# A change to a kernel

A Trainium2 kernel in Tile for eight cores. Each change is traced through the code before it is run; then its result is given, and at the end why.

## The inputs

From the reference program:

~~~python
kernel_name = 'mk_vit_tower_cls_d1_tok_img1024_r4_28602a'
~~~

The reference program's inputs, by name, type and shape, before any split over the cores:

~~~text
x: bfloat16 [8, 512, 256, 4]
cls_tok: bfloat16 [1, 1, 256]
L0_tok_weight: bfloat16 [256, 4]
L0_tok_weighted_sum: bfloat16 [256, 256]
L0_attn_WQ: bfloat16 [256, 256]
L0_attn_WK: bfloat16 [256, 256]
L0_attn_WV: bfloat16 [256, 256]
L0_attn_WO: bfloat16 [256, 256]
L0_ffn_router_w: bfloat16 [256, 8]
L0_ffn_router_b: bfloat16 [8]
L0_ffn_w1: bfloat16 [8, 256, 64]
L0_ffn_w2: bfloat16 [8, 64, 1024]
L0_ffn_lin2_w: bfloat16 [1024, 256]
L0_ffn_lin2_b: bfloat16 [256]
~~~

## The kernel

This version passes the check below.

~~~python
from concourse import bass, mybir
from concourse.libnrt import ArmIdentity, PhysicalAddress
from concourse.kernels.custom_comms.operand import get_peer_info
F32 = mybir.dt.float32
BF = mybir.dt.bfloat16
FH = mybir.dt.float16
ALU = mybir.AluOpType
ACTF = mybir.ActivationFunctionType
AX = mybir.AxisListType
ET = mybir.EngineType
HPB = [4, 2, 1, 1]
PRIO = (
    (0, 20, 30, 40),
    10,
    (25, 35, 50, 60),
    (100, 110, 120, 45, 48),
    (200, 200, 200, 0, 200),
    (200, 200, 200, 45, 200),
)
def input_shard_spec():
    return {"x": (("core_a", "core_b", "hbm"), None, None, None)}
class Plan:
    TICK = 3413.0
    def __init__(self):
        self.ops = []
        self.lastw = {}
        self.readers = {}
        self.avail = {}
        self.ps_class = {}
        self.ps_users = {}
    def psum(self, key, cls):
        self.ps_class[key] = cls
        self.ps_users[key] = set()
    def op(self, eng, fn, r=(), w=(), prio=0, after=(), tbl=None, tag=None):
        engs = dict(eng) if isinstance(eng, dict) else {eng[0]: eng[1]}
        i = len(self.ops)
        deps = set(after)
        rdy = 0
        for k in r:
            deps.update(self.lastw.get(k, ()))
            rdy = max(rdy, self.avail.get(k, 0))
        for k in w:
            deps.update(self.lastw.get(k, ()))
            deps.update(self.readers.get(k, ()))
        for k in r:
            self.readers.setdefault(k, []).append(i)
        for k in w:
            self.lastw[k] = [i]
            self.readers[k] = []
        ps = [k.split("/")[0] for k in (*r, *w) if k.split("/")[0] in self.ps_class]
        for k in ps:
            self.ps_users[k].add(i)
        self.ops.append(
            dict(i=i, engs=engs, fn=fn, deps=deps, prio=prio, rdy=rdy, ps=set(ps), tbl=tbl, tag=tag or (w[0] if w else ""))
        )
        return i
    @staticmethod
    def hop(a, b):
        if a == b:
            return 0 if a == "E" else 125 if a == "V" else 60
        if a == "E":
            return 195
        if b == "E":
            return 165
        return 120
    def pe_time(self, st, pieces):
        t = st
        for n, cols, rows, par in pieces:
            for _ in range(n // par):
                k = int(t // self.TICK)
                while self.pe_tick < k:
                    full = self.pe_cols >= 3060
                    self.pe_run = self.pe_run + 1 if full else 0
                    self.pe_cols = 0
                    self.pe_tick += 1
                clk = 1.2 if self.pe_run == 0 else 2.4 if self.pe_run == 1 else 1.95
                t += max(25.0, cols / clk + 2)
                self.pe_cols += cols * rows / 128 * par
        return t
    def run(self, slots, emit=True):
        free = dict(slots)
        t_eng, done, where, alloc = {}, {}, {}, set()
        pending = sorted(self.ops, key=lambda o: (o["prio"], o["i"]))
        left = {k: len(v) for k, v in self.ps_users.items()}
        release = {c: [0] * n for c, n in slots.items()}
        order = []
        self.pe_tick, self.pe_run, self.pe_cols = 0, 0, 0
        table = None
        mode = None
        ndep = {o["i"]: len(o["deps"]) for o in pending}
        users = {}
        for o in pending:
            for d in o["deps"]:
                users.setdefault(d, []).append(o["i"])
        byid = {o["i"]: o for o in self.ops}
        ready = [o for o in pending if ndep[o["i"]] == 0]
        nleft = len(pending)
        while nleft:
            best = None
            for o in ready:
                new = [k for k in o["ps"] if k not in alloc]
                if any(free[self.ps_class[k]] <= 0 for k in new):
                    continue
                cand = None
                for e, d in o["engs"].items():
                    st = max(t_eng.get(e, 0), o["rdy"])
                    for dd in o["deps"]:
                        st = max(st, done[dd] + self.hop(where[dd], e))
                    for k in new:
                        st = max(st, min(release[self.ps_class[k]]))
                    dur = 0 if e == "E" else d + (1283 if o["tbl"] and table not in (None, o["tbl"]) else 0)
                    if cand is None or st + dur < cand[0] + cand[3]:
                        cand = (st, e, d, dur)
                key = (cand[0], o["prio"], o["i"])
                if best is None or key < best[0]:
                    best = (key, cand, o, new)
            assert best is not None, "planner deadlock"
            _, (st, e, d, dur), o, new = best
            for k in new:
                c = self.ps_class[k]
                alloc.add(k)
                free[c] -= 1
                release[c].remove(min(release[c]))
            if e == "E":
                m = d[0][2]
                if mode is not None and m != mode:
                    st += 108
                mode = m
                end = self.pe_time(st, d)
            else:
                end = st + dur
                if o["tbl"]:
                    table = o["tbl"]
            t_eng[e] = end
            done[o["i"]] = end
            where[o["i"]] = e
            ready.remove(o)
            nleft -= 1
            for u in users.get(o["i"], ()):
                ndep[u] -= 1
                if ndep[u] == 0:
                    ready.append(byid[u])
            order.append((st, len(order), e, end, o))
            for k in o["ps"]:
                left[k] -= 1
                if left[k] == 0:
                    c = self.ps_class[k]
                    free[c] += 1
                    release[c].append(end + 150)
        self.end = max(done.values())
        order.sort(key=lambda x: (x[0], x[1]))
        self.log = [(st, end, e, o["tag"]) for st, _, e, end, o in order]
        if emit:
            for st, _, e, end, o in order:
                o["fn"](e) if len(o["engs"]) > 1 else o["fn"]()
def kernel(tc, ins, outs):
    nc = tc.nc
    out = outs[0]
    ins = {k: v[tuple(slice(None) for _ in v.shape)] for k, v in ins.items()}
    GRP = [list(range(8))]
    pool = tc.sbuf_pool(name="const", bufs=1)
    ps_s = tc.psum_pool(name="ps_s", bufs=2)
    ps_pv = tc.psum_pool(name="ps_pv", bufs=1)
    ps_w = tc.psum_pool(name="ps_w", bufs=3)
    with pool as pool, ps_s as ps_s, ps_pv as ps_pv, ps_w as ps_w:
        body(tc, nc, ins, out, pool, ps_s, ps_pv, ps_w, GRP)
def body(tc, nc, ins, out, pool, ps_s, ps_pv, ps_w, GRP):
    P = Plan()
    T = {}
    def sb(name, shape, dt):
        if name not in T:
            T[name] = pool.tile(shape, dt, name=name)
        return T[name]
    def ps(key, cls, shape, dt):
        P.psum(key, cls)
        pl = {"s": ps_s, "pv": ps_pv, "w": ps_w}[cls]
        def get():
            if key not in T:
                T[key] = pl.tile(shape, dt, name=key.replace(".", "_"), tag=cls)
            return T[key]
        return get
    def load(name, src, shape, eng, t):
        tl = sb(name, shape, BF)
        eng.dma_start(out=tl[:], in_=src)
        P.avail[name] = t
        return tl
    kp = lambda a: a.rearrange("(k p) n -> p k n", p=128)
    xf = ins["x"].rearrange("b h i d -> (b h) (i d)")
    wt = load("wt", ins["L0_tok_weight"].rearrange("(k p) d -> p k d", p=128), [128, 2, 4], nc.scalar, 3500)
    xs = [None] * 4
    xs[0] = load("x0", xf[0:128, :], [128, 1024], nc.sync, 4200)
    ws = load("ws", kp(ins["L0_tok_weighted_sum"]), [128, 2, 256], nc.scalar, 4000)
    wq = load("wq", kp(ins["L0_attn_WQ"]), [128, 2, 256], nc.scalar, 5200)
    wk = load("wk", kp(ins["L0_attn_WK"]), [128, 2, 256], nc.sync, 5200)
    wv = load("wv", kp(ins["L0_attn_WV"]), [128, 2, 256], nc.sync, 5700)
    xs[1] = load("x1", xf[128:256, :], [128, 1024], nc.sync, 6500)
    cls = load("cls", ins["cls_tok"].rearrange("a b c -> (a b) c").to_broadcast([16, 256]), [16, 256], nc.sync, 6600)
    xs[2] = load("x2", xf[256:384, :], [128, 1024], nc.sync, 7300)
    xs[3] = load("x3", xf[384:512, :], [128, 1024], nc.sync, 8000)
    wo = load("wo", kp(ins["L0_attn_WO"]), [128, 2, 256], nc.sync, 9000)
    rw = load("rw", kp(ins["L0_ffn_router_w"]), [128, 2, 8], nc.sync, 9500)
    rb = load("rb", ins["L0_ffn_router_b"].unsqueeze(0).to_broadcast([128, 8]), [128, 8], nc.sync, 9600)
    w1 = sb("w1", [128, 2, 8, 64], BF)
    for k in range(2):
        nc.sync.dma_start(
            out=w1[:, k], in_=ins["L0_ffn_w1"][:, 128 * k : 128 * k + 128, :].rearrange("e p r -> p e r")
        )
    P.avail["w1"] = 10500
    b2 = load("b2", ins["L0_ffn_lin2_b"].unsqueeze(0).to_broadcast([128, 256]), [128, 256], nc.sync, 11000)
    w2 = load("w2", kp(ins["L0_ffn_w2"].rearrange("e r f -> (e r) f")), [128, 4, 1024], nc.sync, 13500)
    l2 = load("l2", kp(ins["L0_ffn_lin2_w"]), [128, 8, 256], nc.sync, 14500)
    recvs = [pool.tile([128, 8, 256], BF, name=f"recv{j}") for j in range(4)]
    V, S, G, E = "V", "S", "G", "E"
    cp = lambda e, o, i: nc.scalar.copy(o, i) if e == S else nc.vector.tensor_copy(o, i)
    idb = sb("idb", [128, 128], BF)
    idh = sb("idh", [128, 128], FH)
    mhalf = sb("mhalf", [128, 1], F32)
    hm = sb("hm", [128, 2, 16], F32)
    km = sb("km", [128, 2], F32)
    vm = sb("vm", [16, 16, 17], F32)
    P.op((G, 135), lambda: nc.gpsimd.memset(idb[:], 1.0), w=["idb"], prio=-10)
    P.op(
        (G, 238),
        lambda: nc.gpsimd.affine_select(
            idb[:], idb[:], pattern=[[-1, 128]], compare_op=ALU.is_equal, fill=0.0, base=0, channel_multiplier=1
        ),
        w=["idb"], prio=-10,
    )
    dg = sb("dg", [128, 2, 4, 128], BF)
    wm = sb("wm", [128, 512], BF)
    P.op((V, 200), lambda: nc.vector.memset(wm[:], 0.0), w=["wm"], prio=-11)
    gw = ps("wmp", "pv", [128, 512], F32)
    for i in range(8):
        P.op((E, [(1, 512, 128, 1)]), lambda: nc.tensor.matmul(gw()[:], wm[:, 0:128], wm[:], start=True, stop=True), r=["wm"], w=["wmp"], prio=-5)
    for oh in range(2):
        P.op(
            (V, 600),
            lambda oh=oh: nc.vector.tensor_tensor(
                out=dg[:, oh],
                in0=idb[:].unsqueeze(1).to_broadcast([128, 4, 128]),
                in1=wt[:, oh, :].unsqueeze(2).to_broadcast([128, 4, 128]),
                op=ALU.mult,
            ),
            r=["idb", "wt"], w=[f"dg/{oh}"], prio=-10,
        )
    P.op((G, 230), lambda: nc.gpsimd.tensor_copy(idh[:], idb[:]), r=["idb"], w=["idh"], prio=-9)
    P.op((G, 60), lambda: nc.gpsimd.memset(mhalf[:], -0.5), w=["mhalf"], prio=-9)
    P.op((G, 60), lambda: nc.gpsimd.memset(hm[:], 1.0), w=["hm"], prio=-9)
    P.op(
        (G, 165),
        lambda: nc.gpsimd.affine_select(
            hm[:], hm[:], pattern=[[128, 2], [-16, 16]], compare_op=ALU.is_ge, fill=0.0, base=0, channel_multiplier=1
        ),
        w=["hm"], prio=-9,
    )
    P.op(
        (G, 165),
        lambda: nc.gpsimd.affine_select(
            hm[:], hm[:], pattern=[[-128, 2], [16, 16]], compare_op=ALU.is_ge, fill=0.0, base=15,
            channel_multiplier=-1,
        ),
        w=["hm"], prio=-9,
    )
    P.op(
        (V, 77),
        lambda: nc.vector.tensor_reduce(
            km[:], hm[:, 0, 0:8].rearrange("p (a b) -> p b a", b=2), axis=AX.X, op=ALU.add
        ),
        r=["hm"], w=["km"], prio=-8,
    )
    P.op((G, 255), lambda: nc.gpsimd.memset(vm[:], 1.0), w=["vm"], prio=-8)
    P.op(
        (G, 463),
        lambda: nc.gpsimd.affine_select(
            vm[:], vm[:], pattern=[[-1, 16], [0, 17]], compare_op=ALU.is_equal, fill=0.0, base=0, channel_multiplier=1
        ),
        w=["vm"], prio=-8,
    )
    vaug = []
    for j in range(4):
        v = sb(f"va{j}", [128, 16, 17], FH)
        P.op((G, 71), lambda v=v: nc.gpsimd.memset(v[:, :, 16:17], 1.0), w=[f"va{j}/1"], prio=-8)
        vaug.append(v)
    wc = [sb(f"wc{ih}", [128, 4, 256], FH) for ih in range(2)]
    for ih in range(2):
        g = ps(f"wcp{ih}", "s", [128, 2, 512], F32)
        for oh in range(2):
            P.op(
                (E, [(1, 512, 128, 1)]),
                lambda g=g, ih=ih, oh=oh: nc.tensor.matmul(
                    g()[:, oh], ws[:, oh, 128 * ih : 128 * ih + 128], dg[:, oh], start=True, stop=True
                ),
                r=["ws", f"dg/{oh}"], w=[f"wcp{ih}/{oh}"], prio=-7,
            )
            P.op(
                {V: 600, S: 480},
                lambda e, g=g, ih=ih, oh=oh: cp(
                    e, wc[ih][:, :, 128 * oh : 128 * oh + 128], g()[:, oh].rearrange("p (d o) -> p d o", d=4)
                ),
                r=[f"wcp{ih}/{oh}"], w=[f"wc{ih}/{oh}"], prio=-7,
            )
    def layernorm(tag, h, hk, n, dst, dk, pr):
        st, mv, ve, rs = (sb(f"{q}_{tag}", [128, k], F32) for q, k in (("st", 6), ("mv", 2), ("ve", 1), ("rs", 1)))
        P.op((V, 333), lambda: nc.vector.bn_stats(st[:n], h()), r=[hk], w=[f"st_{tag}"], prio=pr)
        P.op((V, 75), lambda: nc.vector.bn_aggr(mv[:n], st[:n]), r=[f"st_{tag}"], w=[f"mv_{tag}"], prio=pr)
        P.op((V, 69), lambda: nc.vector.tensor_scalar_add(ve[:n], mv[:n, 1:2], 1e-5), r=[f"mv_{tag}"], w=[f"ve_{tag}"], prio=pr)
        P.op(
            (G, 505),
            lambda: nc.gpsimd.tensor_tensor(out=rs[:n], in0=ve[:n], in1=mhalf[:n], op=ALU.pow),
            r=[f"ve_{tag}", "mhalf"], w=[f"rs_{tag}"], prio=pr - 5,
        )
        P.op(
            (V, 374),
            lambda: nc.vector.tensor_scalar(
                out=dst[:n], in0=h(), scalar1=mv[:n, 0:1], scalar2=rs[:n], op0=ALU.subtract, op1=ALU.mult
            ),
            r=[hk, f"mv_{tag}", f"rs_{tag}"], w=[dk], prio=pr,
        )
    def transpose2(tag, src, sk, n, dst, dk, pr):
        g = ps(f"pt_{tag}", "w", [128, 2, 128], FH)
        def mm():
            for kh in range(2):
                nc.tensor.transpose(g()[:, kh, :n], src[:n, 128 * kh : 128 * kh + 128], idh[:n, :n])
        P.op((E, [(2, n, 128, 1)]), mm, r=[sk, "idh"], w=[f"pt_{tag}"], prio=pr)
        P.op(
            {V: 190, S: 264},
            lambda e: cp(e, dst[:, :, :n], g()[:, :, :n]),
            r=[f"pt_{tag}"], w=[dk], prio=pr,
        )
    hs = [sb(f"h{j}", [128, 256], F32) for j in range(5)]
    qks = [sb(f"qk{j}", [128, 4, 128], FH) for j in range(4)]
    kts = [sb(f"kt{j}", [128, 2, 2, 128], FH) for j in range(4)]
    kcls = sb("kcls", [128, 2, 16], FH)
    vcls = sb("vcls", [16, 16, 17], FH)
    os_ = [sb(f"o{j}", [128, 256], FH) for j in range(5)]
    def cls_front(pr):
        P.op((G, 300), lambda: nc.gpsimd.tensor_copy(hs[4][:16], cls[:]), r=["cls"], w=["h4"], prio=pr)
        hn = sb("hnc", [128, 256], FH)
        hnT = sb("hnTc", [128, 2, 128], FH)
        layernorm("c", lambda: hs[4][:16], "h4", 16, hn, "hnc", pr)
        transpose2("c", hn, "hnc", 16, hnT, "hnTc", pr)
        g = ps("kcp", "w", [128, 2, 16], F32)
        def mm():
            for hf in range(2):
                for kh in range(2):
                    nc.tensor.matmul(
                        g()[:, hf, :], wk[:, kh, 128 * hf : 128 * hf + 128], hnT[:, kh, :16],
                        start=kh == 0, stop=kh == 1,
                    )
        P.op((E, [(4, 16, 128, 1)]), mm, r=["wk", "hnTc"], w=["kcp"], prio=pr)
        P.op(
            (V, 102), lambda: nc.vector.tensor_tensor(out=kcls[:], in0=g()[:], in1=hm[:], op=ALU.mult),
            r=["kcp", "hm"], w=["kcls"], prio=pr,
        )
        g2 = ps("vcp", "w", [16, 256], F32)
        def mm2():
            for kh in range(2):
                nc.tensor.matmul(g2()[:], hnT[:, kh, :16], wv[:, kh, :], start=kh == 0, stop=kh == 1)
        P.op((E, [(2, 256, 128, 1)]), mm2, r=["wv", "hnTc"], w=["vcp"], prio=pr)
        P.op({V: 331, S: 264}, lambda e: cp(e, os_[4][:16], g2()[:]), r=["vcp"], w=["o4"], prio=pr)
        P.op((G, 350), lambda: nc.gpsimd.tensor_copy(vcls[:], vm[:]), r=["vm"], w=["vcls"], prio=pr)
        P.op(
            (V, 335),
            lambda: nc.vector.tensor_tensor(
                out=vcls[:, :, 0:16], in0=g2().rearrange("p (h d) -> p h d", d=16), in1=vm[:, :, 0:16], op=ALU.mult
            ),
            r=["vcp", "vm"], w=["vcls"], prio=pr,
        )
    def front(j, pr):
        g = ps(f"xp{j}", "w", [128, 8, 128], BF)
        xv = xs[j].rearrange("p (i d) -> p d i", d=4)
        xT = sb(f"xT{j}", [128, 8, 128], BF)
        for ih in range(2):
            def tr(ih=ih):
                for d in range(4):
                    nc.tensor.transpose(g()[:, ih * 4 + d, :], xv[:, d, 128 * ih : 128 * ih + 128], idb[:])
            P.op((E, [(4, 128, 128, 1)]), tr, r=[f"x{j}", "idb"], w=[f"xp{j}/{ih}"], prio=pr)
        for ih in range(2):
            P.op(
                {S: 478, V: 340},
                lambda e, ih=ih: cp(e, xT[:, 4 * ih : 4 * ih + 4], g()[:, 4 * ih : 4 * ih + 4]),
                r=[f"xp{j}/{ih}"], w=[f"xT{j}/{ih}"], prio=pr,
            )
        gh = ps(f"hp{j}", "w", [128, 256], F32)
        for ih in range(2):
            def mm(ih=ih):
                for d in range(4):
                    c = 4 * ih + d
                    nc.tensor.matmul(gh()[:], xT[:, c, :], wc[ih][:, d, :], start=c == 0, stop=c == 7)
            P.op((E, [(4, 256, 128, 1)]), mm, r=[f"xT{j}/{ih}", f"wc{ih}/0", f"wc{ih}/1"], w=[f"hp{j}"], prio=pr)
        P.op({S: 264, V: 331}, lambda e: cp(e, hs[j][:], gh()[:]), r=[f"hp{j}"], w=[f"h{j}"], prio=pr + 5)
        hn = sb(f"hn{j}", [128, 256], FH)
        hnT = sb(f"hnT{j}", [128, 2, 128], FH)
        layernorm(f"f{j}", lambda: gh()[:], f"hp{j}", 128, hn, f"hn{j}", pr)
        transpose2(f"f{j}", hn, f"hn{j}", 128, hnT, f"hnT{j}", pr)
        gq = ps(f"qkp{j}", "w", [128, 4, 128], F32)
        def mmq():
            for i, w in enumerate((wq, wk)):
                for hf in range(2):
                    for kh in range(2):
                        nc.tensor.matmul(
                            gq()[:, 2 * i + hf, :], w[:, kh, 128 * hf : 128 * hf + 128], hnT[:, kh, :],
                            start=kh == 0, stop=kh == 1,
                        )
        P.op((E, [(8, 128, 128, 1)]), mmq, r=["wq", "wk", f"hnT{j}"], w=[f"qkp{j}"], prio=pr)
        P.op({S: 478, V: 598}, lambda e: cp(e, qks[j][:], gq()[:]), r=[f"qkp{j}"], w=[f"qk{j}"], prio=pr)
        for a in range(2):
            P.op(
                (V, 140),
                lambda a=a: nc.vector.tensor_scalar_mul(kts[j][:, a], qks[j][:, 2:4, :], km[:, a : a + 1]),
                r=[f"qk{j}", "km"], w=[f"kt{j}/{a}"], prio=pr,
            )
        gv = ps(f"vp{j}", "w", [128, 256], F32)
        def mmv():
            for kh in range(2):
                nc.tensor.matmul(gv()[:], hnT[:, kh, :], wv[:, kh, :], start=kh == 0, stop=kh == 1)
        P.op((E, [(2, 256, 128, 1)]), mmv, r=["wv", f"hnT{j}"], w=[f"vp{j}"], prio=pr)
        P.op(
            {S: 264, V: 331},
            lambda e: cp(e, vaug[j][:, :, 0:16], gv().rearrange("p (h d) -> p h d", d=16)),
            r=[f"vp{j}"], w=[f"va{j}/0"], prio=pr,
        )
    exps = []
    rlall = sb("rlall", [128, 4, 16], F32)
    def attention(j, pr):
        gs = ps(f"sc{j}", "w", [16, 128], F32)
        def mmc():
            for hf in range(2):
                nc.tensor.matmul(gs()[:], kcls[:, hf, :], qks[j][:, hf, :], start=hf == 0, stop=hf == 1)
        P.op((E, [(2, 128, 128, 1)]), mmc, r=["kcls", f"qk{j}"], w=[f"sc{j}"], prio=pr)
        pc = sb(f"pc{j}", [16, 128], BF)
        exps.append(
            P.op(
                (S, 158), lambda: nc.scalar.activation(pc[:], gs()[:], ACTF.Exp, scale=0.25), tbl="exp",
                r=[f"sc{j}"], w=[f"pc{j}"], prio=pr,
            )
        )
        gp = ps(f"pv{j}", "pv", [128, 16, 17], F32)
        P.op(
            (E, [(1, 272, 16, 1)]),
            lambda: nc.tensor.matmul(gp()[:], pc[:], vcls[:], start=True, stop=False, skip_group_check=True),
            r=[f"pc{j}", "vcls"], w=[f"pv{j}"], prio=pr,
        )
        hpb = HPB[j]
        combos = [(hf, a) for hf in range(2) for a in range(2)]
        units = [(combos[u * hpb : (u + 1) * hpb], sp) for u in range(4 // hpb) for sp in range(2)]
        n = hpb * (j + 1)
        for ui, (cs, sp) in enumerate(units):
            key = f"s{j}.{ui}"
            g = ps(key, "s", [128, 2, 512], F32)
            def mms(g=g, cs=cs, sp=sp):
                for i, (hf, a) in enumerate(cs):
                    for kb in range(j + 1):
                        for b in range(2):
                            st = 32 * (2 * sp + b)
                            o = (i * (j + 1) + kb) * 128
                            nc.tensor.matmul(
                                g()[:, b, o : o + 128], kts[kb][st : st + 32, a, hf, :],
                                qks[j][st : st + 32, hf, :], start=True, stop=True,
                            )
            ks = [f"kt{kb}/{a}" for kb in range(j + 1) for a in {a for _, a in cs}]
            P.op((E, [(2 * n, 128, 32, 2)]), mms, r=[f"qk{j}", *ks], w=[key], prio=pr)
            p = sb(f"p{j}_{ui}", [128, 2, hpb, j + 1, 128], BF)
            exps.append(
                P.op(
                    (S, 52 + 2 * n * 128 / 1.2),
                    lambda g=g, p=p: nc.scalar.activation(
                        p.rearrange("p b i k q -> p b (i k q)"), g()[:, :, : n * 128], ACTF.Exp, scale=0.25
                    ),
                    r=[key], w=[f"p{j}_{ui}"], prio=pr, tbl="exp",
                )
            )
            P.op(
                (G, 90 + 2 * hpb * 115),
                lambda p=p: nc.gpsimd.affine_select(
                    p[:, :, :, j, :], p[:, :, :, j, :], pattern=[[0, 2], [0, hpb], [1, 128]],
                    compare_op=ALU.is_ge, fill=0.0, base=0, channel_multiplier=-1,
                ),
                w=[f"p{j}_{ui}"], prio=pr,
            )
            def mmp(p=p, cs=cs, sp=sp, ui=ui):
                for i, (hf, a) in enumerate(cs):
                    for b in range(2):
                        hd = hf * 8 + 2 * (2 * sp + b) + a
                        for kb in range(j + 1):
                            last = ui == len(units) - 1 and i == len(cs) - 1 and b == 1 and kb == j
                            nc.tensor.matmul(
                                gp()[:, hd, :], p[:, b, i, kb, :], vaug[kb][:, hd, :], start=False, stop=last,
                                skip_group_check=True,
                            )
            vk = [f"va{kb}/{q}" for kb in range(j + 1) for q in range(2)]
            P.op((E, [(2 * n, 17, 128, 1)]), mmp, r=[f"p{j}_{ui}", *vk], w=[f"pv{j}"], prio=pr)
        P.op(
            (V, 165), lambda: nc.vector.reciprocal(rlall[:, j], gp()[:, :, 16]), r=[f"pv{j}"], w=[f"rl/{j}"], prio=pr - 1
        )
        P.op(
            (V, 335),
            lambda: nc.vector.tensor_tensor(
                out=os_[j].rearrange("p (h d) -> p h d", d=16),
                in0=gp()[:, :, 0:16],
                in1=rlall[:, j].unsqueeze(2).to_broadcast([128, 16, 16]),
                op=ALU.mult,
            ),
            r=[f"pv{j}", f"rl/{j}"], w=[f"o{j}"], prio=pr - 1,
        )
    obs = [sb(f"ob{j}", [128, 256], BF) for j in range(5)]
    h2bs = [None] * 5
    gel = []
    def post(j, n, pr):
        oT = sb(f"oT{j}", [128, 2, 128], FH)
        transpose2(f"o{j}", os_[j], f"o{j}", n, oT, f"oT{j}", pr)
        g = ps(f"ap{j}", "w", [128, 256], F32)
        def mma():
            for kh in range(2):
                nc.tensor.matmul(g()[:n], oT[:, kh, :n], wo[:, kh, :], start=kh == 0, stop=kh == 1)
        P.op((E, [(2, 256, 128, 1)]), mma, r=["wo", f"oT{j}"], w=[f"ap{j}"], prio=pr)
        h2 = sb(f"h2_{j}", [128, 256], F32)
        P.op(
            (V, 335), lambda: nc.vector.tensor_tensor(out=h2[:n], in0=g()[:n], in1=hs[j][:n], op=ALU.add),
            r=[f"ap{j}", f"h{j}"], w=[f"h2_{j}"], prio=pr,
        )
        hn2 = sb(f"hn2_{j}", [128, 256], FH)
        nT = sb(f"nT{j}", [128, 2, 128], FH)
        layernorm(f"p{j}", lambda: h2[:n], f"h2_{j}", n, hn2, f"hn2_{j}", pr)
        h2b = sb(f"h2b_{j}", [128, 256], F32)
        P.op(
            (G, 623), lambda: nc.gpsimd.tensor_tensor(out=h2b[:n], in0=h2[:n], in1=b2[:n], op=ALU.add),
            r=[f"h2_{j}", "b2"], w=[f"h2b_{j}"], prio=pr + 5,
        )
        h2bs[j] = h2b
        transpose2(f"n{j}", hn2, f"hn2_{j}", n, nT, f"nT{j}", pr)
        gr = ps(f"rp{j}", "w", [128, 8], F32)
        def mmr():
            for kh in range(2):
                nc.tensor.matmul(gr()[:n], nT[:, kh, :n], rw[:, kh, :], start=kh == 0, stop=kh == 1)
        P.op((E, [(2, 8, 128, 1)]), mmr, r=["rw", f"nT{j}"], w=[f"rp{j}"], prio=pr)
        gt = ps(f"tp{j}", "w", [128, 8, 64], F32)
        def mmt():
            for kh in range(2):
                nc.tensor.matmul(gt()[:n], nT[:, kh, :n], w1[:, kh], start=kh == 0, stop=kh == 1)
        P.op((E, [(2, 512, 128, 1)]), mmt, r=["w1", f"nT{j}"], w=[f"tp{j}"], prio=pr)
        lg, mx8, lm, e, z, me, mw = (sb(f"{q}_{j}", [128, 8], F32) for q in ("lg", "mx8", "lm", "e", "z", "me", "mw"))
        es, re = (sb(f"{q}_{j}", [128, 1], F32) for q in ("es", "re"))
        k = lambda *a: [f"{q}_{j}" for q in a]
        P.op(
            (V, 77), lambda: nc.vector.tensor_tensor(out=lg[:n], in0=gr()[:n], in1=rb[:n], op=ALU.add),
            r=[f"rp{j}", "rb"], w=k("lg"), prio=pr,
        )
        P.op((V, 77), lambda: nc.vector.max(mx8[:n], lg[:n]), r=k("lg"), w=k("mx8"), prio=pr)
        P.op(
            (V, 133),
            lambda: nc.vector.tensor_scalar(
                out=lm[:n], in0=lg[:n], scalar1=mx8[:n, 0:1], scalar2=None, op0=ALU.subtract
            ),
            r=k("lg", "mx8"), w=k("lm"), prio=pr,
        )
        ei = P.op(
            (S, 190), lambda: nc.scalar.activation(e[:n], lm[:n], ACTF.Exp, accum_out=es[:n]),
            r=k("lm"), w=k("e", "es"), prio=pr, tbl="exp", after=gel if j == 3 else (),
        )
        if j != 3:
            exps.append(ei)
        else:
            e3.append(ei)
        P.op((V, 14), lambda: nc.vector.memset(mx8[:n, 2:8], 3.0e38), w=k("mx8"), prio=pr)
        P.op(
            (V, 77),
            lambda: nc.vector.match_replace(
                out=z[:n], in_to_replace=mx8[:n], in_values=lg[:n], imm_value=-3.0e38
            ),
            r=k("mx8", "lg"), w=k("z"), prio=pr,
        )
        P.op(
            (V, 77),
            lambda: nc.vector.scalar_tensor_tensor(
                out=me[:n], in0=z[:n], scalar=-2.0e38, in1=e[:n], op0=ALU.is_le, op1=ALU.mult
            ),
            r=k("z", "e"), w=k("me"), prio=pr,
        )
        P.op((V, 75), lambda: nc.vector.reciprocal(re[:n], es[:n]), r=k("es"), w=k("re"), prio=pr)
        P.op((V, 133), lambda: nc.vector.tensor_scalar_mul(mw[:n], me[:n], re[:n]), r=k("me", "re"), w=k("mw"), prio=pr)
        t = sb(f"t{j}", [128, 512], BF)
        P.op(
            (V, 602),
            lambda: nc.vector.tensor_tensor(
                out=t[:n].rearrange("p (e r) -> p e r", r=64),
                in0=gt()[:n],
                in1=mw[:n].unsqueeze(2).to_broadcast([n, 8, 64]),
                op=ALU.mult,
            ),
            r=[f"tp{j}", *k("mw")], w=[f"t{j}"], prio=pr,
        )
        gq = ps(f"tq{j}", "w", [128, 4, 128], BF)
        def trt():
            for kb in range(4):
                nc.tensor.transpose(gq()[:, kb, :n], t[:n, 128 * kb : 128 * kb + 128], idb[:n, :n])
        P.op((E, [(4, n, 128, 1)]), trt, r=[f"t{j}", "idb"], w=[f"tq{j}"], prio=pr)
        tT = sb(f"tT{j}", [128, 4, 128], BF)
        P.op({V: 331, S: 478}, lambda e: cp(e, tT[:, :, :n], gq()[:, :, :n]), r=[f"tq{j}"], w=[f"tT{j}"], prio=pr)
        mx = sb(f"mx{j}", [128, 8, 128], FH) if j != 3 else None
        gg = sb(f"g{j}", [128, 8, 128], BF)
        for half in range(2):
            gm = ps(f"mp{j}.{half}", "w", [128, 4, 128], F32)
            def mmw(gm=gm, half=half):
                for fi in range(4):
                    fb = half * 4 + fi
                    for kb in range(4):
                        nc.tensor.matmul(
                            gm()[:, fi, :n], w2[:, kb, 128 * fb : 128 * fb + 128], tT[:, kb, :n],
                            start=kb == 0, stop=kb == 3,
                        )
            P.op((E, [(16, n, 128, 1)]), mmw, r=["w2", f"tT{j}"], w=[f"mp{j}.{half}"], prio=pr)
            sl = slice(4 * half, 4 * half + 4)
            if j == 3:
                P.op(
                    (S, 478), lambda gm=gm, sl=sl: nc.scalar.activation(gg[:, sl, :n], gm()[:, :, :n], ACTF.Gelu),
                    r=[f"mp{j}.{half}"], w=[f"g{j}/{half}"], prio=pr, tbl="gelu",
                )
            else:
                P.op(
                    {V: 598, S: 478},
                    lambda e, gm=gm, sl=sl: cp(e, mx[:, sl, :n], gm()[:, :, :n]),
                    r=[f"mp{j}.{half}"], w=[f"mx{j}/{half}"], prio=pr,
                )
        if j != 3:
            gelu_ops.append(
                lambda pr: P.op(
                    (S, 950 if n == 128 else 200),
                    lambda: nc.scalar.activation(gg[:, :, :n], mx[:, :, :n], ACTF.Gelu),
                    r=[f"mx{j}/0", f"mx{j}/1"], w=[f"g{j}/0", f"g{j}/1"], prio=pr, after=list(exps), tbl="gelu",
                )
            )
    gelu_ops = []
    e3 = []
    def tail(j, n, pr):
        gg = T[f"g{j}"]
        g = ps(f"yp{j}", "w", [128, 256], F32)
        def mmy():
            for fb in range(8):
                nc.tensor.matmul(g()[:n], gg[:, fb, :n], l2[:, fb, :], start=fb == 0, stop=fb == 7)
        P.op((E, [(8, 256, 128, 1)]), mmy, r=["l2", f"g{j}/0", f"g{j}/1"], w=[f"yp{j}"], prio=pr)
        P.op(
            (V, 335), lambda: nc.vector.tensor_tensor(out=obs[j][:n], in0=g()[:n], in1=h2bs[j][:n], op=ALU.add),
            r=[f"yp{j}", f"h2b_{j}"], w=[f"ob{j}"], prio=pr,
        )
    fp, cp_, ap_, pp, gp_, tp_ = PRIO
    for j in range(4):
        front(j, fp[j])
        if j == 0:
            cls_front(cp_)
    for j in range(4):
        attention(j, ap_[j])
    for j in (0, 1, 2):
        post(j, 128, pp[j])
    post(4, 16, pp[4])
    gel.extend([gelu_ops[0](gp_[0]), gelu_ops[1](gp_[1])])
    post(3, 128, pp[3])
    exps.append(e3[0])
    gelu_ops[2](gp_[2])
    gelu_ops[3](gp_[4])
    for j in (0, 1, 2, 4):
        tail(j, 128 if j < 4 else 16, tp_[j])
    tail(3, 128, tp_[3])
    ok1, ok2 = sb("ok1", [128, 64], BF), sb("ok2", [128, 64], BF)
    ones = sb("ones", [128, 1], BF)
    P.op((G, 60), lambda: nc.gpsimd.memset(ones[:], 1.0), w=["ones"], prio=5)
    rls = [f"rl/{j}" for j in range(4)]
    rlf = rlall.rearrange("p j h -> p (j h)")
    P.op(
        (V, 110),
        lambda: nc.vector.tensor_scalar(out=ok1[:], in0=rlf, scalar1=1e-30, scalar2=None, op0=ALU.is_ge),
        r=rls, w=["ok1"], prio=46,
    )
    P.op(
        (V, 140),
        lambda: nc.vector.scalar_tensor_tensor(
            out=ok2[:], in0=rlf, scalar=1e20, in1=ok1[:], op0=ALU.is_le, op1=ALU.mult
        ),
        r=[*rls, "ok1"], w=["ok2"], prio=46,
    )
    gk = ps("okp", "w", [1, 64], F32)
    P.op(
        (E, [(1, 64, 128, 1)]),
        lambda: nc.tensor.matmul(gk()[:], ones[:], ok2[:], start=True, stop=True),
        r=["ones", "ok2"], w=["okp"], prio=46,
    )
    okm = sb("okm", [1, 1], F32)
    flag = sb("flag", [1, 1], mybir.dt.int32)
    P.op((V, 130), lambda: nc.vector.tensor_reduce(okm[:], gk()[:], axis=AX.X, op=ALU.min), r=["okp"], w=["okm"], prio=46)
    P.op(
        (V, 70),
        lambda: nc.vector.tensor_scalar(out=flag[:], in0=okm[:], scalar1=127.5, scalar2=None, op0=ALU.is_lt),
        r=["okm"], w=["flag"], prio=46,
    )
    with tc.manual_schedule(engines={ET.PE, ET.Activation, ET.DVE, ET.Pool}):
        P.run({"s": 2, "pv": 1, "w": 3})
    unsafe = nc.values_load(flag[0:1, 0:1], min_val=0, max_val=1)
    with tc.If(unsafe > 0, preferred_fallthrough_block=False):
        for key in list(P.ps_class):
            T.pop(key, None)
        P = Plan()
        cm = sb("cm", [128, 128], F32)
        nc.vector.memset(cm[:], 0.0)
        nc.gpsimd.affine_select(
            cm[:], cm[:], pattern=[[-1, 128]], compare_op=ALU.is_ge, fill=-3.0e38, base=0, channel_multiplier=1
        )
        sel = sb("sel", [16, 16, 128], BF)
        nc.vector.tensor_copy(sel[:], idb[0:16, 0:16].unsqueeze(2).to_broadcast([16, 16, 128]))
        kf = sb("kf", [128, 16, 4, 128], FH)
        for hd in range(16):
            for kb in range(4):
                nc.vector.tensor_scalar_mul(
                    kf[:, hd, kb], qks[kb][:, 2 + hd // 8, :], hm[:, hd // 8, hd : hd + 1]
                )
        mxa = sb("mxa", [128, 16, 3], F32)
        tmp = sb("tmp", [128, 128], F32)
        mrow = sb("mrow", [128, 16], F32)
        nm = sb("nm", [128, 16], BF)
        nmT = sb("nmT", [16, 128], BF)
        for j in range(4):
            n = 128 * (j + 1)
            for hd in range(16):
                sq = ps_s.tile([128, 2, 512], F32, name="sq", tag="s")
                nc.tensor.matmul(
                    sq[:, 0, :n], qks[j][:, hd // 8, :], kf[:, hd, 0 : j + 1, :], start=True, stop=True
                )
                nc.vector.tensor_tensor(out=tmp[:], in0=sq[:, 0, n - 128 : n], in1=cm[:], op=ALU.add)
                nc.vector.tensor_reduce(mxa[:, hd, 0:1], tmp[:], axis=AX.X, op=ALU.max)
                if j:
                    nc.vector.tensor_reduce(mxa[:, hd, 1:2], sq[:, 0, : n - 128], axis=AX.X, op=ALU.max)
                else:
                    nc.vector.tensor_copy(mxa[:, hd, 1:2], mxa[:, hd, 0:1])
            scq = ps_w.tile([128, 16], F32, name="scq", tag="w")
            for hf in range(2):
                nc.tensor.matmul(scq[:], qks[j][:, hf, :], kcls[:, hf, :], start=hf == 0, stop=hf == 1)
            nc.vector.tensor_copy(mxa[:, :, 2], scq[:])
            nc.vector.tensor_reduce(mrow[:], mxa[:], axis=AX.X, op=ALU.max)
            nc.vector.tensor_scalar_mul(nm[:], mrow[:], -1.0)
            ntp = ps_w.tile([16, 128], BF, name="ntp", tag="w")
            nc.tensor.transpose(ntp[:], nm[:], idb[:])
            nc.vector.tensor_copy(nmT[:], ntp[:])
            scs = ps_w.tile([16, 128], F32, name="scs", tag="w")
            for hf in range(2):
                nc.tensor.matmul(scs[:], kcls[:, hf, :], qks[j][:, hf, :], start=hf == 0, stop=False)
            nc.tensor.matmul(scs[:], idb[0:16, 0:16], nmT[:], start=False, stop=True)
            pc = T[f"pc{j}"]
            nc.scalar.activation(pc[:], scs[:], ACTF.Exp, scale=0.25)
            pvt = ps_pv.tile([128, 16, 17], F32, name="pvt", tag="pv")
            nc.tensor.matmul(pvt[:], pc[:], vcls[:], start=True, stop=False, skip_group_check=True)
            for hd in range(16):
                st_ = ps_s.tile([128, 2, 512], F32, name="st_", tag="s")
                for kb in range(j + 1):
                    o = slice(128 * kb, 128 * kb + 128)
                    nc.tensor.matmul(st_[:, 0, o], kf[:, hd, kb, :], qks[j][:, hd // 8, :], start=True, stop=False)
                    nc.tensor.matmul(st_[:, 0, o], sel[:, hd, :], nmT[:], start=False, stop=True)
                p = sb(f"ps{hd % 2}", [128, 4, 128], BF)
                nc.scalar.activation(
                    p[:, 0 : j + 1].rearrange("p k q -> p (k q)"), st_[:, 0, :n], ACTF.Exp, scale=0.25
                )
                nc.gpsimd.affine_select(
                    p[:, j, :], p[:, j, :], pattern=[[1, 128]], compare_op=ALU.is_ge, fill=0.0, base=0,
                    channel_multiplier=-1,
                )
                for kb in range(j + 1):
                    nc.tensor.matmul(
                        pvt[:, hd, :], p[:, kb, :], vaug[kb][:, hd, :], start=False, stop=hd == 15 and kb == j,
                        skip_group_check=True,
                    )
            nc.vector.reciprocal(rlall[:, j], pvt[:, :, 16])
            nc.vector.tensor_tensor(
                out=os_[j].rearrange("p (h d) -> p h d", d=16),
                in0=pvt[:, :, 0:16],
                in1=rlall[:, j].unsqueeze(2).to_broadcast([128, 16, 16]),
                op=ALU.mult,
            )
            del gelu_ops[:]
            post(j, 128, 0)
            for f in gelu_ops:
                f(0)
            tail(j, 128, 0)
            for o in P.ops:
                e = next(iter(o["engs"]))
                o["fn"](e) if len(o["engs"]) > 1 else o["fn"]()
            P = Plan()
    nc.scalar.dma_start(out=out[:, 0, :], in_=obs[4][0:8, :])
    for j in range(4):
        nc.scalar.dma_start(out=out[0, 1 + 128 * j : 129 + 128 * j, :], in_=obs[j][:])
    with tc.collective(replica_groups=GRP, shared_outs=[r_[:] for r_ in recvs], sems=4) as cc:
        for j in range(4):
            sem = cc.sems[j]
            for arm in tc.SwitchCoreId([ET.Pool, ET.SP], n=128):
                me_ = arm.logical % 8
                root = ROOTS[arm.logical - me_]
                if me_ != 0:
                    peer = get_peer_info(arm.pa, root)
                    cc.remote_dma(
                        recvs[j][:, me_, :], obs[j][:], remote_sem=sem,
                        pid=peer.peer_pid, routing_id=peer.peer_routing_id, dma_engine_mask=peer.peer_dma_mask,
                    )
                else:
                    cc.wait_entry_barrier(synchronizes=[recvs[j][:]])
                    tot = 0
                    for r in range(1, 8):
                        src = ROOTS_ALL[arm.logical + r]
                        tot += bin(get_peer_info(src, arm.pa).peer_dma_mask).count("1")
                    cc.wait_inc(sem, tot, acquire=[recvs[j][:]])
                    nc.sync.dma_start(
                        out=out[1:8, 1 + 128 * j : 129 + 128 * j, :].rearrange("r p f -> p r f"),
                        in_=recvs[j][:, 1:8, :],
                    )
ROOTS_ALL = {a.logical: a.pa for a in (ArmIdentity(k, n=128) for k in range(128))}
ROOTS = {k: v for k, v in ROOTS_ALL.items() if k % 8 == 0}
~~~

## The check

Each version is built for the chip and then run in the instruction-level simulator with its race detector on. The run must end, and the outputs must be finite and agree with the reference within bounds. A version can fail by a data race, a semaphore race, a deadlock, NaN or inf, wrong values, a read of memory that it has not written, or a refusal by the build. The simulator fills memory that was never written with NaN and refuses most reads of bytes that still belong to an earlier tile. Tile gives a tile its slot at its first write; tiles of one tag take their slots in the order in which the code first writes them, while other ready work may be reordered; a deadlock over slots is found when the kernel is built.

## Change 1, to the kernel above

~~~diff
--- before.py
+++ after.py
@@ -9,18 +9,12 @@
 AX = mybir.AxisListType
 ET = mybir.EngineType
 HPB = [4, 2, 1, 1]
-PRIO = (
-    (0, 20, 30, 40),
-    10,
-    (25, 35, 50, 60),
-    (100, 110, 120, 45, 48),
-    (200, 200, 200, 0, 200),
-    (200, 200, 200, 45, 200),
-)
+PRIO = ((-208, 27, 80, 182), 55, (24, -1, 213, 38), (168, 131, 22, 9, 80), (33, 141, 67, 306, 120), (87, 206, 176, 138, 207))
 def input_shard_spec():
     return {"x": (("core_a", "core_b", "hbm"), None, None, None)}
 class Plan:
     TICK = 3413.0
+    PH = 0
     def __init__(self):
         self.ops = []
         self.lastw = {}
@@ -67,7 +61,7 @@
         t = st
         for n, cols, rows, par in pieces:
             for _ in range(n // par):
-                k = int(t // self.TICK)
+                k = int((t + self.PH) // self.TICK)
                 while self.pe_tick < k:
                     full = self.pe_cols >= 3060
                     self.pe_run = self.pe_run + 1 if full else 0
@@ -77,7 +71,7 @@
                 t += max(25.0, cols / clk + 2)
                 self.pe_cols += cols * rows / 128 * par
         return t
-    def run(self, slots, emit=True):
+    def run(self, slots):
         free = dict(slots)
         t_eng, done, where, alloc = {}, {}, {}, set()
         pending = sorted(self.ops, key=lambda o: (o["prio"], o["i"]))
@@ -150,9 +144,9 @@
         self.end = max(done.values())
         order.sort(key=lambda x: (x[0], x[1]))
         self.log = [(st, end, e, o["tag"]) for st, _, e, end, o in order]
-        if emit:
-            for st, _, e, end, o in order:
-                o["fn"](e) if len(o["engs"]) > 1 else o["fn"]()
+        self.emitted = []
+        for st, _, e, end, o in order:
+            self.emitted.append((o["tag"], (lambda o=o, e=e: o["fn"](e)) if len(o["engs"]) > 1 else o["fn"]))
 def kernel(tc, ins, outs):
     nc = tc.nc
     out = outs[0]
@@ -167,12 +161,14 @@
 def body(tc, nc, ins, out, pool, ps_s, ps_pv, ps_w, GRP):
     P = Plan()
     T = {}
+    redo = False
     def sb(name, shape, dt):
         if name not in T:
             T[name] = pool.tile(shape, dt, name=name)
         return T[name]
     def ps(key, cls, shape, dt):
         P.psum(key, cls)
+        cls = "s" if redo and cls == "w" else cls
         pl = {"s": ps_s, "pv": ps_pv, "w": ps_w}[cls]
         def get():
             if key not in T:
@@ -505,7 +501,6 @@
         )
     obs = [sb(f"ob{j}", [128, 256], BF) for j in range(5)]
     h2bs = [None] * 5
-    gel = []
     def post(j, n, pr):
         oT = sb(f"oT{j}", [128, 2, 128], FH)
         transpose2(f"o{j}", os_[j], f"o{j}", n, oT, f"oT{j}", pr)
@@ -540,6 +535,7 @@
                 nc.tensor.matmul(gt()[:n], nT[:, kh, :n], w1[:, kh], start=kh == 0, stop=kh == 1)
         P.op((E, [(2, 512, 128, 1)]), mmt, r=["w1", f"nT{j}"], w=[f"tp{j}"], prio=pr)
         lg, mx8, lm, e, z, me, mw = (sb(f"{q}_{j}", [128, 8], F32) for q in ("lg", "mx8", "lm", "e", "z", "me", "mw"))
+        th, dn, rd = (sb(f"{q}_{j}", [128, 8], F32) for q in ("th", "dn", "rd"))
         es, re = (sb(f"{q}_{j}", [128, 1], F32) for q in ("es", "re"))
         k = lambda *a: [f"{q}_{j}" for q in a]
         P.op(
@@ -554,14 +550,24 @@
             ),
             r=k("lg", "mx8"), w=k("lm"), prio=pr,
         )
-        ei = P.op(
-            (S, 190), lambda: nc.scalar.activation(e[:n], lm[:n], ACTF.Exp, accum_out=es[:n]),
-            r=k("lm"), w=k("e", "es"), prio=pr, tbl="exp", after=gel if j == 3 else (),
-        )
-        if j != 3:
-            exps.append(ei)
-        else:
-            e3.append(ei)
+        P.op(
+            (S, 60), lambda: nc.scalar.activation(th[:n], lm[:n], ACTF.Tanh, scale=0.5), r=k("lm"), w=k("th"), prio=pr
+        )
+        P.op(
+            (V, 77),
+            lambda: nc.vector.tensor_scalar(
+                out=dn[:n], in0=th[:n], scalar1=-1.0, scalar2=1.0, op0=ALU.mult, op1=ALU.add
+            ),
+            r=k("th"), w=k("dn"), prio=pr,
+        )
+        P.op((V, 75), lambda: nc.vector.reciprocal(rd[:n], dn[:n]), r=k("dn"), w=k("rd"), prio=pr)
+        P.op(
+            (V, 120),
+            lambda: nc.vector.scalar_tensor_tensor(
+                out=e[:n], in0=th[:n], scalar=1.0, in1=rd[:n], op0=ALU.add, op1=ALU.mult, accum_out=es[:n]
+            ),
+            r=k("th", "rd"), w=k("e", "es"), prio=pr,
+        )
         P.op((V, 14), lambda: nc.vector.memset(mx8[:n, 2:8], 3.0e38), w=k("mx8"), prio=pr)
         P.op(
             (V, 77),
@@ -631,7 +637,6 @@
                 )
             )
     gelu_ops = []
-    e3 = []
     def tail(j, n, pr):
         gg = T[f"g{j}"]
         g = ps(f"yp{j}", "w", [128, 256], F32)
@@ -653,50 +658,56 @@
     for j in (0, 1, 2):
         post(j, 128, pp[j])
     post(4, 16, pp[4])
-    gel.extend([gelu_ops[0](gp_[0]), gelu_ops[1](gp_[1])])
     post(3, 128, pp[3])
-    exps.append(e3[0])
-    gelu_ops[2](gp_[2])
-    gelu_ops[3](gp_[4])
+    for i in range(4):
+        gelu_ops[i](gp_[i + i // 3])
     for j in (0, 1, 2, 4):
         tail(j, 128 if j < 4 else 16, tp_[j])
     tail(3, 128, tp_[3])
-    ok1, ok2 = sb("ok1", [128, 64], BF), sb("ok2", [128, 64], BF)
     ones = sb("ones", [128, 1], BF)
     P.op((G, 60), lambda: nc.gpsimd.memset(ones[:], 1.0), w=["ones"], prio=5)
-    rls = [f"rl/{j}" for j in range(4)]
-    rlf = rlall.rearrange("p j h -> p (j h)")
-    P.op(
-        (V, 110),
-        lambda: nc.vector.tensor_scalar(out=ok1[:], in0=rlf, scalar1=1e-30, scalar2=None, op0=ALU.is_ge),
-        r=rls, w=["ok1"], prio=46,
-    )
-    P.op(
-        (V, 140),
-        lambda: nc.vector.scalar_tensor_tensor(
-            out=ok2[:], in0=rlf, scalar=1e20, in1=ok1[:], op0=ALU.is_le, op1=ALU.mult
-        ),
-        r=[*rls, "ok1"], w=["ok2"], prio=46,
-    )
-    gk = ps("okp", "w", [1, 64], F32)
-    P.op(
-        (E, [(1, 64, 128, 1)]),
-        lambda: nc.tensor.matmul(gk()[:], ones[:], ok2[:], start=True, stop=True),
-        r=["ones", "ok2"], w=["okp"], prio=46,
-    )
-    okm = sb("okm", [1, 1], F32)
-    flag = sb("flag", [1, 1], mybir.dt.int32)
-    P.op((V, 130), lambda: nc.vector.tensor_reduce(okm[:], gk()[:], axis=AX.X, op=ALU.min), r=["okp"], w=["okm"], prio=46)
-    P.op(
-        (V, 70),
-        lambda: nc.vector.tensor_scalar(out=flag[:], in0=okm[:], scalar1=127.5, scalar2=None, op0=ALU.is_lt),
-        r=["okm"], w=["flag"], prio=46,
-    )
-    with tc.manual_schedule(engines={ET.PE, ET.Activation, ET.DVE, ET.Pool}):
-        P.run({"s": 2, "pv": 1, "w": 3})
-    unsafe = nc.values_load(flag[0:1, 0:1], min_val=0, max_val=1)
-    with tc.If(unsafe > 0, preferred_fallthrough_block=False):
-        for key in list(P.ps_class):
+    def guard(q, j0, j1, pr):
+        n = 16 * (j1 - j0)
+        ok1, ok2 = sb(f"ok1{q}", [128, n], BF), sb(f"ok2{q}", [128, n], BF)
+        rls = [f"rl/{j}" for j in range(j0, j1)]
+        rlf = rlall[:, j0:j1].rearrange("p j h -> p (j h)")
+        P.op(
+            (V, 110),
+            lambda: nc.vector.tensor_scalar(out=ok1[:], in0=rlf, scalar1=1e-30, scalar2=None, op0=ALU.is_ge),
+            r=rls, w=[f"ok1{q}"], prio=pr,
+        )
+        P.op(
+            (V, 140),
+            lambda: nc.vector.scalar_tensor_tensor(
+                out=ok2[:], in0=rlf, scalar=1e20, in1=ok1[:], op0=ALU.is_le, op1=ALU.mult
+            ),
+            r=[*rls, f"ok1{q}"], w=[f"ok2{q}"], prio=pr,
+        )
+        gk = ps(f"okp{q}", "w", [1, n], F32)
+        P.op(
+            (E, [(1, n, 128, 1)]),
+            lambda: nc.tensor.matmul(gk()[:], ones[:], ok2[:], start=True, stop=True),
+            r=["ones", f"ok2{q}"], w=[f"okp{q}"], prio=pr,
+        )
+        okm = sb(f"okm{q}", [1, 1], F32)
+        flag = sb(f"flag{q}", [1, 1], mybir.dt.int32)
+        P.op(
+            (V, 130), lambda: nc.vector.tensor_reduce(okm[:], gk()[:], axis=AX.X, op=ALU.min),
+            r=[f"okp{q}"], w=[f"okm{q}"], prio=pr,
+        )
+        P.op(
+            (V, 70),
+            lambda: nc.vector.tensor_scalar(out=flag[:], in0=okm[:], scalar1=127.5, scalar2=None, op0=ALU.is_lt),
+            r=[f"okm{q}"], w=[f"flag{q}"], prio=pr,
+        )
+        return flag
+    flag0 = guard("a", 0, 3, 46)
+    flag1 = guard("b", 3, 4, 46)
+    def slow(js):
+        nonlocal P, redo
+        fast = P
+        redo = True
+        for key in ps_keys:
             T.pop(key, None)
         P = Plan()
         cm = sb("cm", [128, 128], F32)
@@ -717,7 +728,7 @@
         mrow = sb("mrow", [128, 16], F32)
         nm = sb("nm", [128, 16], BF)
         nmT = sb("nmT", [16, 128], BF)
-        for j in range(4):
+        for j in js:
             n = 128 * (j + 1)
             for hd in range(16):
                 sq = ps_s.tile([128, 2, 512], F32, name="sq", tag="s")
@@ -730,16 +741,16 @@
                     nc.vector.tensor_reduce(mxa[:, hd, 1:2], sq[:, 0, : n - 128], axis=AX.X, op=ALU.max)
                 else:
                     nc.vector.tensor_copy(mxa[:, hd, 1:2], mxa[:, hd, 0:1])
-            scq = ps_w.tile([128, 16], F32, name="scq", tag="w")
+            scq = ps_s.tile([128, 16], F32, name="scq", tag="s")
             for hf in range(2):
                 nc.tensor.matmul(scq[:], qks[j][:, hf, :], kcls[:, hf, :], start=hf == 0, stop=hf == 1)
             nc.vector.tensor_copy(mxa[:, :, 2], scq[:])
             nc.vector.tensor_reduce(mrow[:], mxa[:], axis=AX.X, op=ALU.max)
             nc.vector.tensor_scalar_mul(nm[:], mrow[:], -1.0)
-            ntp = ps_w.tile([16, 128], BF, name="ntp", tag="w")
+            ntp = ps_s.tile([16, 128], BF, name="ntp", tag="s")
             nc.tensor.transpose(ntp[:], nm[:], idb[:])
             nc.vector.tensor_copy(nmT[:], ntp[:])
-            scs = ps_w.tile([16, 128], F32, name="scs", tag="w")
+            scs = ps_s.tile([16, 128], F32, name="scs", tag="s")
             for hf in range(2):
                 nc.tensor.matmul(scs[:], kcls[:, hf, :], qks[j][:, hf, :], start=hf == 0, stop=False)
             nc.tensor.matmul(scs[:], idb[0:16, 0:16], nmT[:], start=False, stop=True)
@@ -778,35 +789,60 @@
             for f in gelu_ops:
                 f(0)
             tail(j, 128, 0)
+            for key in P.ps_class:
+                T.pop(key, None)
             for o in P.ops:
                 e = next(iter(o["engs"]))
                 o["fn"](e) if len(o["engs"]) > 1 else o["fn"]()
             P = Plan()
-    nc.scalar.dma_start(out=out[:, 0, :], in_=obs[4][0:8, :])
-    for j in range(4):
-        nc.scalar.dma_start(out=out[0, 1 + 128 * j : 129 + 128 * j, :], in_=obs[j][:])
-    with tc.collective(replica_groups=GRP, shared_outs=[r_[:] for r_ in recvs], sems=4) as cc:
-        for j in range(4):
-            sem = cc.sems[j]
-            for arm in tc.SwitchCoreId([ET.Pool, ET.SP], n=128):
-                me_ = arm.logical % 8
-                root = ROOTS[arm.logical - me_]
-                if me_ != 0:
-                    peer = get_peer_info(arm.pa, root)
+        P = fast
+        redo = False
+    def send(cc, js):
+        for j in js:
+            nc.sync.dma_start(out=out[0, 1 + 128 * j : 129 + 128 * j, :], in_=obs[j][:])
+        for arm in tc.SwitchCoreId([ET.Pool, ET.SP], n=128):
+            me_ = arm.logical % 8
+            root = ROOTS[arm.logical - me_]
+            if me_ != 0:
+                peer = get_peer_info(arm.pa, root)
+                for j in js:
                     cc.remote_dma(
-                        recvs[j][:, me_, :], obs[j][:], remote_sem=sem,
+                        recvs[j][:, me_, :], obs[j][:], remote_sem=cc.sems[j],
                         pid=peer.peer_pid, routing_id=peer.peer_routing_id, dma_engine_mask=peer.peer_dma_mask,
                     )
-                else:
-                    cc.wait_entry_barrier(synchronizes=[recvs[j][:]])
-                    tot = 0
-                    for r in range(1, 8):
-                        src = ROOTS_ALL[arm.logical + r]
-                        tot += bin(get_peer_info(src, arm.pa).peer_dma_mask).count("1")
-                    cc.wait_inc(sem, tot, acquire=[recvs[j][:]])
+            else:
+                cc.wait_entry_barrier(synchronizes=[recvs[j][:] for j in js])
+                tot = 0
+                for r in range(1, 8):
+                    src = ROOTS_ALL[arm.logical + r]
+                    tot += bin(get_peer_info(src, arm.pa).peer_dma_mask).count("1")
+                for j in js:
+                    cc.wait_inc(cc.sems[j], tot, acquire=[recvs[j][:]])
                     nc.sync.dma_start(
                         out=out[1:8, 1 + 128 * j : 129 + 128 * j, :].rearrange("r p f -> p r f"),
                         in_=recvs[j][:, 1:8, :],
                     )
+    P.run({"s": 2, "pv": 1, "w": 3})
+    ps_keys = list(P.ps_class)
+    tags = [t for t, _ in P.emitted]
+    cut = 1 + max(tags.index(t) for t in ("ob0", "ob1", "ob2", "ob4", "flaga", "rs_p3", "h2b_3"))
+    hot = {ET.PE, ET.Activation, ET.DVE, ET.Pool}
+    with tc.collective(replica_groups=GRP, shared_outs=[r_[:] for r_ in recvs], sems=4) as cc:
+        with tc.manual_schedule(engines=hot):
+            for _, f in P.emitted[:cut]:
+                f()
+            live = {k: T[k] for k in ps_keys if k in T}
+            bad0 = nc.values_load(flag0[0:1, 0:1], min_val=0, max_val=1)
+            with tc.If(bad0 > 0, preferred_fallthrough_block=False):
+                slow((0, 1, 2))
+            T.update(live)
+            nc.sync.dma_start(out=out[:, 0, :], in_=obs[4][0:8, :])
+            send(cc, (0, 1, 2))
+            for _, f in P.emitted[cut:]:
+                f()
+            bad1 = nc.values_load(flag1[0:1, 0:1], min_val=0, max_val=1)
+            with tc.If(bad1 > 0, preferred_fallthrough_block=False):
+                slow((3,))
+            send(cc, (3,))
 ROOTS_ALL = {a.logical: a.pa for a in (ArmIdentity(k, n=128) for k in range(128))}
 ROOTS = {k: v for k, v in ROOTS_ALL.items() if k % 8 == 0}
~~~

### Trace

1. The hunks, in order.
- `PRIO`: new numbers, which reorder planning for tags "s", "pv" and "w".
- `PH = 0`: added to the tick.
- `run` fills `self.emitted` with (tag, closure) pairs instead of calling them.
- `ps`: under `redo`, class "w" becomes "s".
- `post`: `Exp` with `accum_out` becomes Tanh, `dn`, `rd` and a fused DVE op with `accum_out=es`; `gel` and `e3` go.
- The gelu calls become one loop.
- The guard splits into `flaga` (j 0..2) and `flagb` (j 3).
- The redo path becomes `slow(js)`, with all PSUM in tags "s" and "pv".
- `send` batches the remote DMAs; output DMAs move to `nc.sync`.
- The collective now encloses the manual schedule, both Ifs and both sends, split at `cut`.

2. `PH`: `int((t + 0) // TICK)` is unchanged. Each deferred closure binds its own values with `lambda o=o, e=e`, so late calling does not pick up the last loop value. Single-engine entries pass `o["fn"]` itself, which the conditional expression evaluates per iteration. This closes.

3. Can the new priorities strand a PSUM slot? The planner counts `free` per class and starts a new tile no earlier than `release`, which is the last user's end plus 150. Sorted by start, that last user therefore precedes the new first write. The nested case in "w" is `tp{j}`, held until `mw`, which needs `rp{j}`. Both become ready on `nT{j}` with equal priority, and `rp` has the lower index, so `rp` goes first. Its only reader, `lg`, needs no further slot. Three held `tp` tiles each already have their `rp`. `xp` ends with copies, and `hp` needs PE, V, G and S work but no further "w" slot to finish. No cycle is formed.

4. Does the Tanh form give exp? With th = tanh(lm/2), `dn` = -th + 1 and e = (th + 1)/dn = exp(lm). Since lm <= 0, th lies in (-1, 0] and `dn` in [1, 2), so no division by zero. At lm = 0, e = 1; at lm = -2, th = -0.7616 and e = 0.2384/1.7616 = 0.1353. The writers are ordered: `th` by S, `dn` and `rd` by V, then `e` and `es` by V. Tiles are [128, 8] fp32, `es` [128, 1], all in SBUF, legal for both engines.

5. Does `accum_out=es` on `scalar_tensor_tensor` add along the row? `re` = 1/es needs the sum of eight values. The Trainium skill describes accumulator outputs on VectorE ops but does not say which reduction this call uses; `op1` is multiply, so a product would be wrong. Nothing printed sets a reduction other than a sum. This stays a residual doubt on values.

6. Gelu loop: posts run 0, 1, 2, 4, so `gelu_ops` has four entries; `gp_[i + i // 3]` gives indices 0, 1, 2, 4. `after=list(exps)` holds the attention exps. Removing `gel` drops only a table-grouping dependency; data dependencies remain in `r`. Closed.

7. Guards: a has n = 48 and b has n = 16. `rlall[:, 0:3]` flattens to [128, 48]; the matmul gives [1, 48], min-reduced to [1, 1]. A column that is all good sums to 128 > 127.5. `r` names rl/0..2 or rl/3, written by the reciprocals. Right writers, right shapes.

8. What is open in PSUM at `cut`? Banks: "s" 2 slots of 4 KiB is four banks, "pv" one, "w" three, eight in all. `cut` passes `rs_p3`, which follows `h2_3`, `ap3`, `oT3` and `o3`. So every score unit and `pv3` has had its last reader emitted: "s" and "pv" are free. Only "w" tiles of j = 3 can remain open. `slow` uses no "w": `scq`, `ntp` and `scs` take tag "s", and `post` and `tail` go through `redo`. No slot is wanted from a live tile.

9. Do two "s" slots suffice in `slow`? For j = 0: `sq` tiles alternate, each read before the second one after it is written. In `post`: `pt_o`, `ap` (read by `h2`), `pt_n`, then `rp` and `tp` fill both slots. Next comes `tq`: `lg` has read `rp` earlier in `P.ops`, so that slot is free while `tp` also has its reader `t` before `tq`. Then `mp0.0`, `mp0.1` and `yp0`, each after an earlier reader. For j = 2 the sequence is identical; for j = 3 gelu reads `mp3` directly. Every wait is on something emitted earlier.

10. Name handling: does `T` hand a stale tile to a later closure? `slow` pops `ps_keys`, runs with a fresh `Plan`, and pops `P.ps_class` before each emission. Then `T.update(live)` restores the fast tiles. A key such as `ap0` left by `slow((0, 1, 2))` and not overwritten would matter only if a later fast op used it; `ob0`, `ob1`, `ob2` and `ob4` lie before `cut`, so their chains are finished. Keys of j = 3 first written later are not created there. `nonlocal P, redo` with `P = fast` and `redo = False` restore both. `slow((3,))` reuses `cm`, `kf` and `sel` from `T` but rewrites them, so an untaken first If leaves nothing unwritten.

11. Does anything after `cut` hang behind Pool? On core 0, Pool may sit in `wait_inc`. The Pool ops are masks, memsets, copies, `rs_*`, `h2b_*` and `ones`; the last ones, `rs_p3` and `h2b_3`, are in the max, and `ones` feeds `flaga`. Core 0's remaining compute is on PE, ACT and DVE. Senders do not wait for core 0's results, so no cross-core cycle appears.

12. Semaphores: `cc.sems[j]` stays one per j. Core 0 waits for `tot` on each of the first three, then on the fourth; each sender issues exactly one `remote_dma` per j. The Trainium skill's warning about two DMAs sharing one semaphore does no harm here: seven senders share each `cc.sems[j]`, but core 0 waits for their whole sum `tot`. Waits acquire `recvs[j]` before the SP read.

13. Do obs reads race with writes? `obs[0..2]` are written by the fast path or the first If, both before `send`; `slow((3,))` writes only `obs[3]`, sent afterwards. `obs[4]` precedes `cut` through `ob4`. Output rows 1 + 128j are disjoint between j, and row 0 is separate. Tile orders the SP reads after the DVE writers.

14. Whether an If and a core switch may sit inside the manual schedule is decided by builder code not printed. SBUF growth is small: about a hundred bytes per `post` plus guard scraps.

15. Weighing: no certain fault was found. The riskiest new access is `slow` allocating PSUM in mid-plan; it closes by `rs_p3` in `cut` and by `cls = "s" if redo and cls == "w" else cls`. The remaining doubts are the nesting and the accumulator's reduction. The forecast is a pass.

Verdict before the run: it passes the check (chance of passing: 73 in 100).

### Result

The version passed the check.

## Why change 1 passed

A near version deadlocked:

~~~text
concourse.bass_interp.DeadlockException: Deadlock detected!
Tile scq_1646 (needed by I-1488, BassTileConditionalBlock from kernel.py::825) is waiting for a slot of tag 'w' of pool 'ps_w' (bufs=3); only 1 of that tag's slots is held (by yp3_1464), but this control-flow block can't start until as many are free as its body uses.
If the tiles on a line above must be live at the same time, raise bufs= for their tag or give some of them another tag.
Core 0, ins I-2556, InstDMACopy from kernel.py::791 deadlocked waiting for instruction I-1848, InstTensorTensor from kernel.py::637 to complete in instruction I-2556
[cut]
~~~

From that version to this one (the hunks that bear on the fault; 5 others are left out):

~~~diff
--- before.py
+++ after.py
@@ -10,5 +10,5 @@
 ET = mybir.EngineType
 HPB = [4, 2, 1, 1]
-PRIO = ((-34, -31, 56, 173), 58, (11, 95, 200, 44), (100, 109, 60, 69, 103), (120, 169, 134, 179, 94), (115, 140, 71, 212, 208))
+PRIO = ((-208, 27, 80, 182), 55, (24, -1, 213, 38), (168, 131, 22, 9, 80), (33, 141, 67, 306, 120), (87, 206, 176, 138, 207))
 def input_shard_spec():
     return {"x": (("core_a", "core_b", "hbm"), None, None, None)}
@@ -162,4 +162,5 @@
     P = Plan()
     T = {}
+    redo = False
     def sb(name, shape, dt):
         if name not in T:
@@ -168,4 +169,5 @@
     def ps(key, cls, shape, dt):
         P.psum(key, cls)
+        cls = "s" if redo and cls == "w" else cls
         pl = {"s": ps_s, "pv": ps_pv, "w": ps_w}[cls]
         def get():
@@ -696,6 +705,7 @@
     flag1 = guard("b", 3, 4, 46)
     def slow(js):
-        nonlocal P
+        nonlocal P, redo
         fast = P
+        redo = True
         for key in ps_keys:
             T.pop(key, None)
@@ -732,5 +742,5 @@
                 else:
                     nc.vector.tensor_copy(mxa[:, hd, 1:2], mxa[:, hd, 0:1])
-            scq = ps_w.tile([128, 16], F32, name="scq", tag="w")
+            scq = ps_s.tile([128, 16], F32, name="scq", tag="s")
             for hf in range(2):
                 nc.tensor.matmul(scq[:], qks[j][:, hf, :], kcls[:, hf, :], start=hf == 0, stop=hf == 1)
@@ -738,8 +748,8 @@
             nc.vector.tensor_reduce(mrow[:], mxa[:], axis=AX.X, op=ALU.max)
             nc.vector.tensor_scalar_mul(nm[:], mrow[:], -1.0)
-            ntp = ps_w.tile([16, 128], BF, name="ntp", tag="w")
+            ntp = ps_s.tile([16, 128], BF, name="ntp", tag="s")
             nc.tensor.transpose(ntp[:], nm[:], idb[:])
             nc.vector.tensor_copy(nmT[:], ntp[:])
-            scs = ps_w.tile([16, 128], F32, name="scs", tag="w")
+            scs = ps_s.tile([16, 128], F32, name="scs", tag="s")
             for hf in range(2):
                 nc.tensor.matmul(scs[:], kcls[:, hf, :], qks[j][:, hf, :], start=hf == 0, stop=False)
@@ -787,4 +797,5 @@
             P = Plan()
         P = fast
+        redo = False
     def send(cc, js):
         for j in js:
~~~

The easiest place to break is the first `If`: it stands at `cut`, in mid-plan, and its body allocates PSUM. The rule comes from the message: the block "can't start until as many are free as its body uses". A tile that is live across the block and read only after it therefore starves the body when its tag is one that the body uses and too few slots of that tag are left.

In the near version `scq`, `ntp` and `scs` took tag "w", as did the tiles of `post` and `tail`. `yp3` was held. Its reader is the `obs[3]` add in `tail`. The awaited I-1848 is likely a different add, one inside the redo body: its number lies after `scq_1646`, which the body allocates, and before the output copy I-2556, which follows the block. Two of the three slots were free, which is too few. The message still shows `yp3` held, so its reader stands after the block, and each waited for the other. The block is the first `If`: the second stands after the whole plan, where `yp3` has been read. The message itself names it only as `BassTileConditionalBlock` at `kernel.py::825`.

In this version `cls = "s" if redo and cls == "w" else cls` and the three `ps_s.tile(..., tag="s")` lines take "w" out of the body. `cut` includes `rs_p3`, which follows `h2_3` and hence `o3`. All score tiles and `pv3` have then been read, so both "s" slots and the "pv" slot are free whatever "w" holds. `PRIO` also differs and may have moved `yp3`; no run separates the two edits.

On a chip. No chip run of this version is shown, and a pass in the simulator leaves that open.

The trace in hindsight. The forecast was right. Step 8 decided it, with step 9 showing that two "s" slots carry the body.

Step 11 is false where it says "Pool may sit in `wait_inc`": without `block_collective=True` the call executes nothing and holds no engine; later accesses to the acquired `recvs[j]` wait. The step also says that core 0's remaining compute is on PE, ACT and DVE, which leaves out `slow((3,))`: that body runs `affine_select`, the `pow` and the `h2b` add on Pool. Its conclusion of no cycle stands, since `wait_inc` does not hold Pool.

The pass settles step 5's doubt about `accum_out` as far as the checked values show, and step 14's about nesting the If and the core switch; neither could be settled from the printed text. Whether the run took either redo body is not shown.

To carry over. When a Tile conditional is moved into the middle of a schedule, list for each PSUM tag the slots its body uses and the tiles still unread at that point. A body whose PSUM tiles are all first written inside it, as here, needs its full count free before it starts.
